# A change to a kernel

A Trainium2 kernel in raw Bass. Each change is traced through the code before it is run; then its result is given, and at the end why.

## The inputs

From the reference program:

~~~python
kernel_name = 'mk_conv_seq_d4_conv_nhwc96_r2_2deded'
~~~

The reference program's inputs, by name, type and shape:

~~~text
x: float32 [8, 64, 64, 48]
L0_conv_w_qkv: float32 [48, 144]
L0_conv_b_qkv: float32 [144]
L0_conv_w_ln: float32 [48, 48]
L0_conv_b_ln: float32 [48]
L0_conv_bn_gamma: float32 [48]
L0_conv_bn_beta: float32 [48]
L0_conv_bn_mean: float32 [48]
L0_conv_bn_var: float32 [48]
L0_conv_w1: float32 [1, 1, 96, 96]
L0_conv_b1: float32 [96]
L0_conv_w2: float32 [3, 3, 96, 96]
L0_conv_b2: float32 [96]
L0_conv_w3: float32 [1, 1, 96, 48]
L0_conv_b3: float32 [48]
L1_conv_dw_kernel: float32 [3, 3, 1, 48]
L1_conv_dw_bias: float32 [48]
L1_conv_pw_kernel: float32 [1, 1, 48, 48]
L1_conv_pw_bias: float32 [48]
L1_conv_gamma: float32 [48]
L1_conv_beta: float32 [48]
L1_conv_moving_mean: float32 [48]
L1_conv_moving_var: float32 [48]
L2_conv_Wr: float32 [48, 4]
L2_conv_br: float32 [4]
L2_conv_Wpw: float32 [4, 48, 192]
L2_conv_bpw: float32 [4, 192]
L2_conv_Wdw: float32 [4, 3, 3, 192]
L2_conv_bdw: float32 [4, 192]
L2_conv_Wpwl: float32 [4, 192, 48]
L2_conv_bpwl: float32 [4, 48]
L2_conv_g1: float32 [192]
L2_conv_b1: float32 [192]
L2_conv_m1: float32 [192]
L2_conv_v1: float32 [192]
L2_conv_g2: float32 [192]
L2_conv_b2: float32 [192]
L2_conv_m2: float32 [192]
L2_conv_v2: float32 [192]
L2_conv_g3: float32 [48]
L2_conv_b3: float32 [48]
L2_conv_m3: float32 [48]
L2_conv_v3: float32 [48]
L3_conv_dw_kernel: float32 [3, 3, 1, 48]
L3_conv_dw_bias: float32 [48]
L3_conv_pw_kernel: float32 [1, 1, 48, 48]
L3_conv_pw_bias: float32 [48]
L3_conv_gamma: float32 [48]
L3_conv_beta: float32 [48]
L3_conv_moving_mean: float32 [48]
L3_conv_moving_var: float32 [48]
~~~

## The kernel

This version passes the check below. Parts that the changes do not touch are left out, as marked.

~~~python
from contextlib import ExitStack
import concourse.bass as bass
from concourse import mybir
F32 = mybir.dt.float32
F32R = mybir.dt.float32r
ALU = mybir.AluOpType
ACT = mybir.ActivationFunctionType
AX = mybir.AxisListType
IMAGES, H, W, C = 8, 64, 64, 48
C2 = 2 * C
TOKENS = H * W
PAIRS = H // 2
HALF = TOKENS // 2
WQ = 4
RUN = W // WQ
EXPERTS = 4
M = 192
M1 = 128
M2 = M - M1
TAPS = 9
WP = W + 2
BANK = 512
CHUNKS = TOKENS // BANK
PCHUNKS = HALF // BANK
ROWS = BANK // W
Q_AT, X_AT, K_AT, TOK = 0, C, 2 * C, 3 * C + 1
SUMS = 2 * C + 1
BN_EPS = 1e-3
SLOPE = 0.2
L0, L1, L3, L2 = 0, 1, 2, 3
Z_VAR, Z_GAMMA, Z_MEAN, Z_BETA, Z_BLN, Z_B3, Z_B2 = range(7)
Z_ROWS = 7
T_VAR, T_GAMMA, T_MEAN, T_BETA = 0, 3, 6, 9
T_DWB1, T_PWB1, T_DWB3, T_PWB3 = 12, 13, 14, 15
T_S1, T_S3, T_BPWL = 16, 28, 40
T_ROWS = 44
U_VAR, U_GAMMA, U_MEAN, U_BETA, U_BPW, U_BDW, U_WDW = 0, 2, 4, 6, 8, 12, 16
U_ROWS = U_WDW + EXPERTS * TAPS
Y_DW, Y_DWB, Y_B1, Y_B3 = 0, 2 * TAPS, 2 * TAPS + 2, 2 * TAPS + 4
Y_ALL = Y_B3 + 1
E_BOTTOM, E_OTHER, E_ALL = M1, M1 + M2, M1 + 3 * M2
BEHIND = 128 - C2
APART = C2 - BEHIND
B_COPIES, WT_COPIES, X2_COPIES = 7, 16, 4
X_LOADS = 3 * WQ
Y1_BUFFERS = 3
class Ring:
    def __init__(self, banks, readers, first_free=False):
        assert len(readers) % 2 == 0
        self.banks, self.readers, self.first_free = banks, readers, first_free
    def bank(self, k):
        return self.banks[k % 2]
    def take(self, pe, image, k):
        sem, each, nth = self.readers[k - 2]
        if k >= 2:
            pe.wait_ge(sem, image * each + nth)
        elif not self.first_free and (not isinstance(image, int) or image > 0):
            pe.wait_ge(sem, image * each)
        return self.banks[k % 2]
class Chain:
    def __init__(self, sem, each):
        self.sem, self.each = sem, each
    def begin(self, engine, image):
        self.engine, self.image, self.k = engine, image, 0
    def __call__(self, instruction):
        instruction.then_inc(self.sem, 1)
        self.k += 1
        self.engine.wait_ge(self.sem, self.image * self.each + self.k)
    def end(self):
        assert self.k == self.each, self.k
def columns(ap, offset, dims):
    return bass.AP(ap.tensor, ap.offset + offset, [list(ap.ap[0])] + [list(d) for d in dims])
def twice(row_ap):
    (rs, rn), (es, en) = row_ap.ap
    return bass.AP(row_ap.tensor, row_ap.offset, [[rs, rn], [0, 2], [es, en]])
def conv_chain_kernel(nc, a, out):
    ctx = ExitStack()
    with ctx:
        def sb(name, shape, dt=F32):
            return ctx.enter_context(nc.sbuf_tensor(name, shape, dt))
        def sem(name):
            return ctx.enter_context(nc.semaphore(name))
        def row(name):
            return a[name].rearrange("(o n) -> o n", o=1)
# ... lines 85 to 121 left out
        y1 = sb("y1", [C2, Y1_BUFFERS, BANK])
        y1_parts = sb("y1_parts", [128, 2, H + 2, WP], F32R)
        y1_h, y1_l = (y1_parts[0:C2, part, :, :] for part in range(2))
# ... lines 125 to 141 left out
        def scratch(partitions, width):
            at = scratch_used[0]
            scratch_used[0] += width
            assert scratch_used[0] <= (H + 2) * WP
            return h1a_flat[0:partitions, at:at + width]
        tab0, tab96, tab192 = scratch(Z_ROWS, C2), scratch(T_ROWS, C2), scratch(U_ROWS, M)
        wqkv, wln, w1a, w1b = scratch(C + 1, 3 * C), scratch(C, C), scratch(C, C2), scratch(C2 + 1, C2)
# ... lines 149 to 153 left out
        wt_beside = {n: [ot[0:C2, (2 * k + part) * 3 * C2:(2 * k + part + 1) * 3 * C2].rearrange("p (k o) -> p k o", k=3)
                         for part in range(2)] for k, n in enumerate((L1, L3))}
        w2_f, wt_f = scratch(C2, TAPS * C2), scratch(C2, 6 * C2)
        banks = [ctx.enter_context(nc.psum_tensor(f"bank{n}", [128, BANK], F32)) for n in range(8)]
        norm_loaded = sem("norm_loaded")
        first_loaded, w2_loaded, loaded = sem("first_loaded"), sem("w2_loaded"), sem("loaded")
        wt_placed = sem("wt_placed")
        cleared, masks_ready = sem("cleared"), sem("masks_ready")
        prep_pe, prep_dve, prep_act = (sem(n) for n in ("prep_pe", "prep_dve", "prep_act"))
        x_loaded = sem("x_loaded")
        xt_done, qk_done, g_done, m2_done, xqt_done = (sem(n) for n in ("xt_done", "qk_done", "g_done", "m2_done", "xqt_done"))
        conv1_done, conv2_done, w3_done, l1_done = (sem(n) for n in ("conv1_done", "conv2_done", "w3_done", "l1_done"))
        rw_done, expand_done, project_done, l3_done, outt_done = (sem(n) for n in ("rw_done", "expand_done", "project_done", "l3_done", "outt_done"))
        xcm_ready, squared, q4_ready, root_q, root_k = (sem(n) for n in ("xcm_ready", "squared", "q4_ready", "root_q", "root_k"))
        norm_q, norm_k = sem("norm_q"), sem("norm_k")
        u_ready, q_scaled, k_scaled = sem("u_ready"), sem("q_scaled"), sem("k_scaled")
        gt_ready, w1_ready = sem("gt_ready"), sem("w1_ready")
        xq_ready, y1_linear, y1_max, y1h_ready, y1l_ready, y1l_last = (
            sem(n) for n in ("xq_ready", "y1_linear", "y1_max", "y1h_ready", "y1l_ready", "y1l_last"))
        y2_slope, y2_ready, v_ready, ah1_ready, al1_ready = (sem(n) for n in ("y2_slope", "y2_ready", "v_ready", "ah1_ready", "al1_ready"))
        b_copied = {n: (sem(f"b{n}_first_copied"), sem(f"b{n}_rest_copied")) for n in (L1, L3)}
        x2_ready, x2h_ready, x2l_ready, x2_copied = (sem(n) for n in ("x2_ready", "x2h_ready", "x2l_ready", "x2_copied"))
        mean_ready, rwz_ready, rw_ready = (sem(n) for n in ("mean_ready", "rwz_ready", "rw_ready"))
        tap1_ready = sem("tap1_ready")
        diag_ready, taps_done = sem("diag_ready"), sem("taps_done")
        h1b_ready, h1a_ready, h2_ready = (sem(n) for n in ("h1b_ready", "h1a_ready", "h2_ready"))
        v3_ready, ah3_ready, al3_ready = (sem(n) for n in ("v3_ready", "ah3_ready", "al3_ready"))
        sync_waits = sem("sync_waits")
        outc_ready, ot_ready, stored = sem("outc_ready"), sem("ot_ready"), sem("stored")
        attn_chain, attn2_chain = Chain(sem("attn_chain"), 5), Chain(sem("attn2_chain"), 2)
        weight_chain = Chain(sem("weight_chain"), 11)
        rk_ready, mean_sum, pc_ready = sem("rk_ready"), sem("mean_sum"), sem("pc_ready")
        project_weight_chain = Chain(sem("project_weight_chain"), 4)
        tap_step = sem("tap_step")
        A_XT, A_QK, A_G, A_M2, A_XQ = 0, 4, 12, 13, 14
        ring_a = Ring(banks[0:2], [(xcm_ready, 4, n + 1) for n in range(4)]
                      + [(squared, 16, 2 * n + 2) for n in range(8)]
                      + [(gt_ready, 2, 2), (w1_ready, 1, 1)]
                      + [(xq_ready, CHUNKS, n + 1) for n in range(CHUNKS)])
        B_W3, B_L1, B_RW, B_HALO, B_E = 0, 4, 8, 9, 10
        ring_b = Ring(banks[2:4], [(v_ready, PCHUNKS, n + 1) for n in range(PCHUNKS)]
                      + [(x2_ready, PCHUNKS, n + 1) for n in range(PCHUNKS)]
                      + [(rwz_ready, 1, 1), (h1b_ready, 6, 2)]
                      + [(h1b_ready, 6, n + 3) for n in range(4)] + [(h1a_ready, 8, n + 1) for n in range(8)])
        C_1, C_2 = 0, 8
        ring_c = Ring(banks[4:6], [(y1_linear, CHUNKS, n + 1) for n in range(CHUNKS)]
                      + [(y2_ready, CHUNKS, n + 1) for n in range(CHUNKS)])
        D_P, D_L3, D_OUT = 0, 4, 8
        ring_d = Ring(banks[6:8], [(ah3_ready, PCHUNKS, n + 1) for n in range(PCHUNKS)]
                      + [(outc_ready, PCHUNKS, n + 1) for n in range(PCHUNKS)]
                      + [(ot_ready, 4, n + 1) for n in range(4)], first_free=True)
        UNIT_ROWS = 2 * ROWS
        OTHER_UNITS = PAIRS // UNIT_ROWS
        UNITS = OTHER_UNITS + H // UNIT_ROWS
        FIRST_STEPS, PAIR_STEPS = 2 * TAPS, 2 * (TAPS - 1)
        TAP_STEPS = FIRST_STEPS + (UNITS - 2) // 2 * PAIR_STEPS
        BY_CONV1, BY_CONV2, BY_PROJECT = 0, CHUNKS, 2 * CHUNKS
        steps_at = (0, 1, 1, 1, 0, 1, 0, 0) + (8, 5, 5, 5, 5, 4, 4, 4) + (1, 1, 1, 3)
        assert sum(steps_at) == TAP_STEPS
        def unit(n):
            if n < OTHER_UNITS:
                r0 = n * UNIT_ROWS
                return h1b, dwb[:, r0:r0 + UNIT_ROWS, :], 1, r0
            r0 = (n - OTHER_UNITS) * UNIT_ROWS
            return h1a, dwa[:, r0:r0 + UNIT_ROWS, :], 0, r0
        def tap_input(n, t):
            src, _, _, r0 = unit(n)
            return src[:, r0 + t // 3:r0 + t // 3 + UNIT_ROWS, t % 3:t % 3 + W]
        def tap_of_step(s):
            if s < FIRST_STEPS:
                return s % 2, s // 2
            pair, rest = divmod(s - FIRST_STEPS, PAIR_STEPS)
            return 2 + 2 * pair + rest % 2, 1 + rest // 2
        def last_step(n):
            return FIRST_STEPS + n // 2 * PAIR_STEPS - 1 + n % 2
        def finished_at(place):
            done = sum(steps_at[:place])
            return [n for n in range(UNITS) if done < last_step(n) <= done + steps_at[place]]
        PE_UNITS = (2, 3)
        PE_CHUNKS = len(PE_UNITS) * UNIT_ROWS * W // BANK
        PE_BANKS = (0, 1, 4, 5)
        tap_diag = tok[:, :, :, :].rearrange("p b i c -> p (b i c)")[:, 0:TAPS * 128]
        loads, first_loads = [], []
        def load(dst, src):
            loads.append((dst, src))
        def both(table, r0, rows, src):
            return table[r0:r0 + rows, :].rearrange("r (a c) -> r a c", a=2), twice(src)
# ... lines 241 to 250 left out
        NORM_LOADS = 9
# ... lines 252 to 261 left out
        for r0, name in ((T_S1, "L1_conv_dw_kernel"), (T_S3, "L3_conv_dw_kernel")):
            dw = a[name].rearrange("h w o c -> h (w o) c")
            for g, (even, odd) in enumerate(((1, 2), (0, 1), (None, 0), (2, None))):
                for par, kh in enumerate((even, odd)):
                    if kh is not None:
                        load(tab96[r0 + 3 * g:r0 + 3 * g + 3, par * C:(par + 1) * C], dw[kh])
# ... lines 268 to 279 left out
        br_row = row("L2_conv_br")
        load(br[:, :], bass.AP(br_row.tensor, br_row.offset, [[0, 128], [1, EXPERTS]]))
        for r0, name in ((U_VAR, "L2_conv_v1"), (U_VAR + 1, "L2_conv_v2"), (U_GAMMA, "L2_conv_g1"),
                         (U_GAMMA + 1, "L2_conv_g2"), (U_MEAN, "L2_conv_m1"), (U_MEAN + 1, "L2_conv_m2"),
                         (U_BETA, "L2_conv_b1"), (U_BETA + 1, "L2_conv_b2")):
            load(tab192[r0:r0 + 1, :], row(name))
        for r0, rows, src in ((U_BPW, EXPERTS, a["L2_conv_bpw"]), (U_BDW, EXPERTS, a["L2_conv_bdw"]),
                              (U_WDW, EXPERTS * TAPS, a["L2_conv_Wdw"].rearrange("e h w m -> (e h w) m"))):
            load(tab192[r0:r0 + rows, :], src)
        cleared_tiles = [w1b, tab96, w3eo]
        def y1_tokens(k):
            return columns(y1[:, :, :], (k % Y1_BUFFERS) * BANK, [[WQ, PAIRS], [1, WQ], [128, 4]])
        def y1_view(tile, k):
            par, i0 = k // 4, 4 * (k % 4)
            return columns(tile[:, :, :], (1 + par) * WP + 1 + i0, [[2 * WP, PAIRS], [RUN, WQ], [1, 4]])
        def tokens(at, outer=()):
            return columns(tok[:, :, :, :], at, [*outer, [TOK, 2 * RUN], [1, C]])
        def token(par, i, at, n):
            return tok[:, par, i, at:at + n]
        def after(engine, semaphore, value):
            if not isinstance(value, int) or value > 0:
                engine.wait_ge(semaphore, value)
        marks = {}
        H1B_WRITES, H1A_WRITES = 6, 8
        POOL_CHUNKS = CHUNKS - 1
        BEFORE = -1
        expand_beside = {BEFORE: (0, 1), 7: (), 8: (9, 10, 11), **{k: (k + 2,) for k in range(7)}}
        block = ctx.enter_context(nc.Block())
        @block.vector
        def _(dve):
            for n, tile in enumerate(cleared_tiles):
                nc.vector.memset(tile[:], 0.0).then_inc(cleared, 1)
            steps = [0]
            def step(instruction, name=None):
                instruction.then_inc(prep_dve, 1)
                steps[0] += 1
                dve.wait_ge(prep_dve, steps[0])
                if name is not None:
                    marks[name] = steps[0]
# ... lines 319 to 328 left out
            def fold_norm(inv, shift, gamma, mean, beta):
                step(nc.vector.reciprocal(inv, inv))
                step(nc.vector.tensor_tensor(inv, inv, gamma, ALU.mult))
                step(nc.vector.tensor_tensor(shift, inv, mean, ALU.mult))
                step(nc.vector.tensor_tensor(shift, beta, shift, ALU.subtract))
# ... lines 334 to 375 left out
            def prepare_norms():
                dve.wait_ge(prep_pe, 10)
                step(nc.vector.tensor_copy(col96[:, :], banks[7][0:C2, 0:T_ROWS]))
                step(nc.vector.tensor_copy(colm[:, :, :], banks[6][:, 0:2 * 64].rearrange("p (c u) -> p c u", c=2)[:, :, 0:U_ROWS]), "columns")
                step(nc.vector.tensor_scalar_add(inv96[:, L1:], col96[:, T_VAR:T_VAR + 3], BN_EPS))
                step(nc.vector.tensor_scalar_add(invm[:, :, :], colm[:, :, U_VAR:U_VAR + 2], BN_EPS), "variances")
# ... lines 382 to 442 left out
            def norms_end(image):
                attn2_chain.begin(dve, image)
                dve.wait_ge(root_q, image + 1)
                attn2_chain(nc.vector.reciprocal(r[:, 0, :], s2[:, 0, :]))
                attn2_chain(nc.vector.tensor_tensor(r[:, 0, :], r[:, 0, :], u[:, 0, :], ALU.mult))
                q = tokens(Q_AT)
                nc.vector.tensor_tensor(q, q, columns(r[:, :, :], 0, [[1, 2 * RUN], [0, C]]), ALU.mult).then_inc(q_scaled, 1)
                attn2_chain.end()
            def sums_out(image):
                bank = ring_a.bank(A_G)
                dve.wait_ge(g_done, image + 1)
                nc.vector.tensor_copy(gt[:, :], bank[0:SUMS, 0:C]).then_inc(gt_ready, 1)
                nc.vector.tensor_tensor(gm[:, :], bank[0:SUMS, 0:C], gram_mask[:, :], ALU.mult).then_inc(gt_ready, 1)
            def conv1_weights(image):
                bank = ring_a.bank(A_M2)
                dve.wait_ge(m2_done, image + 1)
                nc.vector.tensor_scalar_max(rk[:, :], bank[0:C, C2:C2 + 1], 1e-12).then_inc(norm_k, 1)
                dve.wait_ge(root_k, image + 1)
                nc.vector.reciprocal(rk[:, :], rk[:, :]).then_inc(rk_ready, 1)
                dve.wait_ge(rk_ready, image + 1)
                nc.vector.tensor_scalar(w1_cur[0:C, :], bank[0:C, 0:C2], rk[:, 0:1], None, ALU.mult).then_inc(w1_ready, 1)
            def depthwise_at(image, place, steps=slice(None)):
                if image is not None:
                    done = sum(steps_at[:place])
                    chosen = range(done, done + steps_at[place])[steps]
                    depthwise(image, chosen.start, chosen.stop)
            def depthwise(image, s0, s1, skipped=0):
                for s in range(s0, s1):
# ... lines 471 to 476 left out
                    if n >= 2 and t == 1:
                        dve.wait_ge(tap1_ready, (UNITS - 2) * image + n - 1 - (len(PE_UNITS) if skipped else 0))
                    if t == 0:
                        nc.vector.tensor_scalar(dst, tap_input(n, 0), weight, dyn[:, Y_DWB + c:Y_DWB + c + 1],
                                                ALU.mult, ALU.add).then_inc(tap_step, 1)
                    else:
                        dve.wait_ge(tap_step, TAP_STEPS * image + s - 1 - skipped)
                        nc.vector.scalar_tensor_tensor(out=dst, in0=tap_input(n, t), scalar=weight,
                                                       in1=dst, op0=ALU.mult, op1=ALU.add).then_inc(tap_step, 1)
            def halo_out(f):
                bank = ring_b.bank(B_HALO)
                dve.wait_ge(expand_done, 13 * f + 1)
                for n, (half, r) in enumerate(((slice(0, M2), PAIRS + 1), (slice(M2, M1), 0))):
                    nc.vector.tensor_scalar(h1b[half, r, 1:W + 1], bank[half, n * W:(n + 1) * W],
                                            dyn[half, Y_B1 + 1:Y_B1 + 2], 0.0, ALU.add, ALU.max).then_inc(h1b_ready, 1)
            def h1b_rows(f, n):
                par, g = n % 2, n // 2
                r0 = 1 + 2 * ROWS * g + par
                dve.wait_ge(expand_done, 13 * f + n + 2)
                nc.vector.tensor_scalar(h1b[:, r0:r0 + 2 * ROWS - 1:2, 1:W + 1],
                                        ring_b.bank(B_E + n)[:, :].rearrange("p (j w) -> p j w", w=W),
                                        dyn[:, Y_B1 + 1:Y_B1 + 2], 0.0, ALU.add, ALU.max).then_inc(h1b_ready, 1)
            def conv1_out(image, f):
                if image is not None:
                    after(dve, l3_done, PCHUNKS * (image - 1))
                    after(dve, x2_copied, 16 * X2_COPIES * image)
                if f is not None:
                    halo_out(f)
                for k in range(BEFORE, CHUNKS + 1):
                    for n in expand_beside[k] if f is not None else ():
                        if n < 4:
                            h1b_rows(f, n)
                    if k < 1 or image is None:
                        continue
                    depthwise_at(f, BY_CONV1 + k - 1)
                    dve.wait_ge(y1_linear, CHUNKS * image + k)
                    buffer = (k - 1) % Y1_BUFFERS
                    nc.vector.scalar_tensor_tensor(out=y1[:, buffer, :], in0=y1[:, buffer, :], scalar=SLOPE,
                                                   in1=y1[:, buffer, :], op0=ALU.mult, op1=ALU.max).then_inc(y1_max, 1)
                if image is not None:
                    dve.wait_ge(y1h_ready, CHUNKS * image + CHUNKS)
                    nc.vector.tensor_tensor(y1_view(y1_l, CHUNKS - 1), y1_tokens(CHUNKS - 1),
                                            y1_view(y1_h, CHUNKS - 1).bitcast(F32), ALU.subtract).then_inc(y1l_last, 1)
            def conv2_out(f, back):
                for k in range(CHUNKS):
                    low = k // 2 - 1 if k >= 3 and k % 2 == 1 else None
                    if low is None:
                        depthwise_at(back, BY_CONV2 + k)
                    else:
                        depthwise_at(back, BY_CONV2 + k, steps=slice(0, 1))
                        l1_low_part(f, low)
                        depthwise_at(back, BY_CONV2 + k, steps=slice(1, None))
                    dve.wait_ge(y2_slope, CHUNKS * f + k + 1)
                    dst = y2[(k // 2) % 2][:, (k % 2) * BANK:(k % 2 + 1) * BANK]
                    nc.vector.scalar_tensor_tensor(out=dst, in0=ring_c.bank(C_2 + k)[0:C2, :],
                                                   scalar=col0[:, Z_B2:Z_B2 + 1], in1=dst,
                                                   op0=ALU.add, op1=ALU.max).then_inc(y2_ready, 1)
                    if k >= 2 and k % 2 == 0:
                        w3_out(f, k // 2 - 1)
            def w3_out(f, m):
                dve.wait_ge(w3_done, PCHUNKS * f + m + 1)
                if m >= 2:
                    dve.wait_ge(ah1_ready, PCHUNKS * f + m - 1)
                x_in = columns(xcm[0:C2, :], m * ROWS * WQ, [[1, ROWS * WQ], [128, RUN]])
                nc.vector.scalar_tensor_tensor(
                    out=v[:, m % 2, :].rearrange("p (a b) -> p a b", b=RUN),
                    in0=ring_b.bank(B_W3 + m)[0:C2, :].rearrange("p (a b) -> p a b", b=RUN),
                    scalar=col0[:, Z_B3:Z_B3 + 1], in1=x_in, op0=ALU.add, op1=ALU.add).then_inc(v_ready, 1)
            def l1_low_part(f, m):
                dve.wait_ge(ah1_ready, PCHUNKS * f + m + 1)
                low_part(a_h[L1], a_l[L1], v, m).then_inc(al1_ready, 1)
            def low_part(hi, lo, src, m):
                rows = slice(m * ROWS + 1, (m + 1) * ROWS + 1)
                return nc.vector.scalar_tensor_tensor(
                    out=lo[:, rows, 1:W + 1], in0=src[:, m % 2, :].rearrange("p (j w) -> p j w", w=W), scalar=0.0,
                    in1=hi[:, rows, 1:W + 1].bitcast(F32), op0=ALU.max, op1=ALU.subtract)
            def l3_low_part(b, m):
                dve.wait_ge(v3_ready, PCHUNKS * b + m + 1)
                dve.wait_ge(ah3_ready, PCHUNKS * b + m + 1)
                low_part(a_h[L3], a_l[L3], v, m).then_inc(al3_ready, 1)
            def x2_low_part(f, m):
                dve.wait_ge(x2h_ready, PCHUNKS * f + m + 1)
                rows = slice(m * ROWS, (m + 1) * ROWS)
                nc.vector.tensor_tensor(x2_l[:, rows, :], y1[:, m % 2, :].rearrange("p (j w) -> p j w", w=W),
                                        x2_h[:, rows, :].bitcast(F32), ALU.subtract).then_inc(x2l_ready, 1)
            def mean_out(f):
                dve.wait_ge(x2_ready, PCHUNKS * f + PCHUNKS)
                nc.vector.tensor_reduce(mean[:, :], msum[:, :], axis=AX.X, op=ALU.add).then_inc(mean_sum, 1)
                dve.wait_ge(mean_sum, f + 1)
                nc.vector.tensor_scalar(mean_b[:, :], ones[0:C2, :], mean[:, 0:1], 1.0 / TOKENS, ALU.mult, ALU.mult)\
                    .then_inc(mean_ready, 1)
            def route(f):
                dve.wait_ge(rw_done, f + 1)
                nc.vector.tensor_tensor(rwz[:, :], ring_b.bank(B_RW)[:, 0:EXPERTS], br[:, :], ALU.add).then_inc(rwz_ready, 1)
            def mix(chain, dst, src):
                chain(nc.vector.tensor_scalar(dst, src[:, 0, :], rw[0:dst.shape[0], 0:1], None, ALU.mult))
                for e in range(1, EXPERTS):
                    chain(nc.vector.scalar_tensor_tensor(out=dst, in0=src[:, e, :], scalar=rw[0:dst.shape[0], e:e + 1],
                                                         in1=dst, op0=ALU.mult, op1=ALU.add))
# ... lines 576 to 644 left out
        def wait(sp, semaphore, value):
            if not isinstance(value, int) or value > 0:
                sp.wait_ge(semaphore, value)
                sp.sem_inc(sync_waits, 1)
        def x_rows(image):
            return a["x"][image].rearrange("(j b) (q i) c -> b q j i c", b=2, q=WQ)
        def load_x(sp, image):
            src = x_rows(image)
            wait(sp, xqt_done, CHUNKS * image)
            for n in range(2 * WQ):
                par, q = n % 2, n // 2
                sp.dma_start(tok[q::WQ, par, :, X_AT:X_AT + C], src[par, q]).then_inc(x_loaded, 16)
            for q in range(WQ):
                sp.dma_start(tok[q::WQ, 1, :, Q_AT:Q_AT + C], src[0, q]).then_inc(x_loaded, 16)
        def copy_beside(sp, n, half):
            r0, rows = half * PAIRS // 2, PAIRS // 2
# ... lines 661 to 673 left out
        def copy_x2(sp, f):
            wait(sp, x2h_ready, PCHUNKS * f + PCHUNKS)
            wait(sp, x2l_ready, PCHUNKS * f + PCHUNKS)
            wait(sp, project_done, PCHUNKS * f)
            for par in range(2):
                for n, src in enumerate((x2_h, x2_l)):
                    sp.dma_start(x2[par][n * C:(n + 1) * C, :].bitcast(F32).rearrange("p (j w) -> p j w", w=W),
                                 src[par * C:(par + 1) * C, :, :].bitcast(F32)).then_inc(x2_copied, 16)
        def store(sp, image):
            wait(sp, ot_ready, 4 * image + 4)
            dst = out[image].rearrange("(j b) (q i) c -> q j b (i c)", b=2, q=WQ)
            for q in range(WQ):
                sp.dma_start(dst[q], ot[q::WQ, :].rearrange("p (b n) -> p b n", b=2)).then_inc(stored, 16)
        def beside_l1(sp, f):
            for half in range(2):
                chunks = 3 + half
                wait(sp, ah1_ready, PCHUNKS * f + chunks)
                wait(sp, al1_ready, PCHUNKS * f + chunks)
                wait(sp, conv2_done, CHUNKS * f + 3 + 2 * half)
                copy_beside(sp, L1, half)
        def beside_l3(sp, b, l1_images):
            for half in range(2):
                wait(sp, l1_done, PCHUNKS * l1_images - 2 + 2 * half)
                chunks = 3 + half
                wait(sp, ah3_ready, PCHUNKS * b + chunks)
                wait(sp, al3_ready, PCHUNKS * b + chunks)
                copy_beside(sp, L3, half)
        @block.sync
        def _(sp):
# ... lines 703 to 719 left out
            def iteration(f, attn, back):
                if attn is not None:
                    load_x(sp, attn)
                beside_l1(sp, f)
                if back is not None:
                    beside_l3(sp, back, f + 1)
                copy_x2(sp, f)
                if back is not None:
                    store(sp, back)
# ... lines 729 to 733 left out
            store(sp, IMAGES - 1)
            sp.wait_ge(stored, 16 * WQ * IMAGES)
        @block.gpsimd
        def _(pool):
            nc.gpsimd.memset(ident[:, :], 0.0).then_inc(masks_ready, 1)
            nc.gpsimd.memset(gram_mask[:, :], 0.0).then_inc(masks_ready, 1)
            pool.wait_ge(masks_ready, 2)
            nc.gpsimd.affine_select(out=ident[:, :], in_=ident[:, :], compare_op=ALU.not_equal, fill=1.0,
                                    base=0, pattern=[[-1, 128]], channel_multiplier=1).then_inc(masks_ready, 1)
            nc.gpsimd.affine_select(out=gram_mask[:, :], in_=gram_mask[:, :], compare_op=ALU.not_equal, fill=1.0,
                                    base=-C, pattern=[[-1, C]], channel_multiplier=1).then_inc(masks_ready, 1)
            def scale_k(image):
                pool.wait_ge(squared, 16 * image + 16)
                pool.wait_ge(u_ready, image + 1)
                k = tokens(K_AT)
                nc.gpsimd.tensor_tensor(k, k, columns(u[:, :, :], 2 * RUN, [[1, 2 * RUN], [0, C]]), ALU.mult).then_inc(k_scaled, 1)
            def split_y1(image):
                for k in range(POOL_CHUNKS):
                    pool.wait_ge(y1h_ready, CHUNKS * image + k + 1)
                    nc.gpsimd.tensor_tensor(y1_view(y1_l, k), y1_tokens(k), y1_view(y1_h, k).bitcast(F32),
                                            ALU.subtract).then_inc(y1l_ready, 1)
            scale_k(0)
            split_y1(0)
            with pool.Fori(1, IMAGES) as image:
                scale_k(image)
                split_y1(image)
        @block.tensor
        def _(pe):
            pe.wait_ge(norm_loaded, 16 * NORM_LOADS)
            pe.wait_ge(masks_ready, 4)
            nc.tensor.transpose(banks[0][0:C2, 0:Z_ROWS], tab0[:, :], ident[0:Z_ROWS, 0:Z_ROWS]).then_inc(prep_pe, 1)
            pe.wait_ge(prep_dve, marks["bn_fold"])
# ... lines 766 to 775 left out
            def prepare_columns():
                pe.wait_ge(loaded, 16 * len(loads))
                nc.tensor.transpose(banks[7][0:C2, 0:T_ROWS], tab96[:, :], ident[0:T_ROWS, 0:T_ROWS]).then_inc(prep_pe, 1)
                nc.tensor.transpose(banks[6][:, 0:U_ROWS], tab192[:, 0:M1], ident[0:U_ROWS, 0:U_ROWS]).then_inc(prep_pe, 1)
                for half in range(2):
                    nc.tensor.matmul(banks[6][half * M2:(half + 1) * M2, 64:64 + U_ROWS], tab192[:, M1:M],
                                     ident[0:U_ROWS, 0:U_ROWS], start=True, stop=True).then_inc(prep_pe, 1)
            def prepare_biases():
                pe.wait_ge(prep_dve, marks["columns"])
                for n, (layer, t) in enumerate(((L1, T_DWB1), (L3, T_DWB3))):
                    nc.tensor.matmul(banks[7][0:C2, 64 + n:65 + n], pw[layer][0:C, :], col96[0:C, t:t + 1],
                                     start=True, stop=True).then_inc(prep_pe, 1)
            def transpose_x(image, chunks):
                for n in chunks:
                    if n == 0:
                        pe.wait_ge(x_loaded, 16 * X_LOADS * (image + 1))
                    bank = ring_a.take(pe, image, A_XT + n)
                    for m in range(4):
                        i = 4 * n + m
                        last = nc.tensor.transpose(bank[0:C2, m * 128:(m + 1) * 128],
                                                   token(1, i, Q_AT, C2), ident[:, :])
                    last.then_inc(xt_done, 1)
            def attention_scores(image):
                for n in range(8):
                    bank = ring_a.take(pe, image, A_QK + n)
                    if n % 2 == 0:
                        pe.wait_ge(xcm_ready, 4 * image + n // 2 + 1)
                    for m in range(2):
                        i = 2 * n + m
                        last = nc.tensor.matmul(bank[:, m * 2 * C2:(m + 1) * 2 * C2], xcm[:, i * 128:(i + 1) * 128],
                                                qkw[:, :], start=True, stop=True)
                    last.then_inc(qk_done, 1)
            def attention_sums(image):
                bank = ring_a.take(pe, image, A_G)
                pe.wait_ge(k_scaled, image + 1)
                for par in range(2):
                    for i in range(RUN):
                        first, final = par == 0 and i == 0, par == 1 and i == RUN - 1
                        last = nc.tensor.matmul(bank[0:SUMS, 0:C], token(par, i, X_AT, SUMS), token(par, i, K_AT, C),
                                                start=first, stop=final)
                last.then_inc(g_done, 1)
            def attention_weights(image):
                bank = ring_a.take(pe, image, A_M2)
                pe.wait_ge(gt_ready, 2 * image + 2)
                nc.tensor.matmul(bank[0:C, 0:C2], gt[:, :], wva_aug[:, :], start=True, stop=True)
                nc.tensor.matmul(bank[0:C, C2:C2 + 1], gm[:, :], ones[0:SUMS, 0:1], start=True, stop=True).then_inc(m2_done, 1)
            def conv1(image, f):
                for k in range(BEFORE, CHUNKS + 1):
# ... lines 824 to 832 left out
                    if image is not None and k > 0:
                        if k == 1:
                            pe.wait_ge(w1_ready, image + 1)
                        bank = ring_c.take(pe, image, C_1 + k - 1)
                        pe.wait_ge(xq_ready, CHUNKS * image + k)
                        nc.tensor.matmul(bank[0:C2, :], w1_cur[:, :], xq[:, (k - 1) % 2, :], start=True, stop=True)\
                            .then_inc(conv1_done, 1)
                    for n in expand_beside[k] if f is not None else ():
                        expand(f, n)
            def conv2(image):
                for k in range(CHUNKS):
                    bank = ring_c.take(pe, image, C_2 + k)
                    for n, (wgt, src) in enumerate(((w2_h, y1_h), (w2_l, y1_h), (w2_h, y1_l))):
                        if k == 0 and n == 0:
                            pe.wait_ge(y1h_ready, CHUNKS * image + CHUNKS)
                        if k == 0 and n == 2:
                            pe.wait_ge(y1l_ready, POOL_CHUNKS * image + POOL_CHUNKS)
                            pe.wait_ge(y1l_last, image + 1)
                        for t in range(TAPS):
                            rows, cols = slice(k * ROWS + t // 3, k * ROWS + t // 3 + ROWS), slice(t % 3, t % 3 + W)
# ... lines 853 to 857 left out
            def w3(image, m):
                bank = ring_b.take(pe, image, B_W3 + m)
                pe.wait_ge(y2_ready, CHUNKS * image + 2 * m + 2)
                rows = y2[m % 2].rearrange("p (j b w) -> p j b w", b=2, w=W)
                for par in range(2):
                    last = nc.tensor.matmul(bank[0:C2, :], w3eo[:, par, :], rows[:, :, par, :], start=par == 0, stop=par == 1)
                last.then_inc(w3_done, 1)
# ... lines 865 to 878 left out
            def routing(image):
                bank = ring_b.take(pe, image, B_RW)
                pe.wait_ge(mean_ready, image + 1)
                nc.tensor.matmul(bank[:, 0:EXPERTS], mean_b[:, :], wr[:, :], start=True, stop=True).then_inc(rw_done, 1)
            def expand_rows(out_ap, at, par, rows, start, stop):
                src = x2[par][:, rows.start * W:rows.stop * W]
                nc.tensor.matmul(out_ap, ew_h[:, at:at + M1], src, start=start, stop=False)
                return nc.tensor.matmul(out_ap, ew_l[:, at:at + M1], src, start=False, stop=stop)
            def expand_halo(image):
                pe.wait_ge(weight_chain.sem, weight_chain.each * (image + 1))
                pe.wait_ge(x2_copied, 16 * X2_COPIES * (image + 1))
                bank = ring_b.take(pe, image, B_HALO)
                half = PAIRS // 2
                expand_rows(bank[:, 0:W], E_OTHER, 0, slice(half, half + 1), True, True)
                expand_rows(bank[:, W:2 * W], E_BOTTOM, 1, slice(half - 1, half), True, True).then_inc(expand_done, 1)
            def expand(image, n):
                bank = ring_b.take(pe, image, B_E + n)
                par, g = n % 2, (n if n < 4 else n - 4) // 2
                parts = (((E_OTHER, g), (E_BOTTOM, g + 2)) if n < 4 else ((0, g),))
                for part, (at, g) in enumerate(parts):
                    last = expand_rows(bank[:, :], at, par, slice(g * ROWS, (g + 1) * ROWS), part == 0, part == len(parts) - 1)
                last.then_inc(expand_done, 1)
            def last_taps(image):
                pe.wait_ge(diag_ready, TAPS)
                for n, b in enumerate(PE_BANKS):
                    pe.wait_ge(h1a_ready, H1A_WRITES * image + 2 * (((n + 1) * ROWS + 1) // (2 * ROWS) + 1))
                    for t in range(TAPS):
                        r0 = n * ROWS + t // 3
                        last = nc.tensor.matmul(banks[b][:, :], tap_diag[:, t * 128:(t + 1) * 128],
                                                h1a[:, r0:r0 + ROWS, t % 3:t % 3 + W], start=t == 0, stop=t == TAPS - 1)
                    last.then_inc(taps_done, 1)
# ... lines 910 to 930 left out
            def out_tokens(image):
                for n in range(4):
                    bank = ring_d.take(pe, image, D_OUT + n)
                    if n == 0:
                        pe.wait_ge(outc_ready, PCHUNKS * image + PCHUNKS)
                    for m in range(4):
                        i = 4 * n + m
                        last = nc.tensor.transpose(bank[:, m * C2:(m + 1) * C2], outc[:, i::RUN], ident[0:C2, 0:C2])
                    last.then_inc(outt_done, 1)
            def l1(image, chunks):
                pair_conv(image, L1, ring_b, B_L1, l1_done, chunks)
            def l3(image):
                pair_conv(image, L3, ring_d, D_L3, l3_done, range(PCHUNKS))
# ... lines 944 to 996 left out
        def _(act):
# ... lines 998 to 1000 left out
            def x_out(image, chunks):
                for n in chunks:
                    act.wait_ge(xt_done, 4 * image + n + 1)
                    nc.scalar.activation(xcm[0:C2, n * BANK:(n + 1) * BANK], ring_a.bank(A_XT + n)[0:C2, :], ACT.Copy)\
                        .then_inc(xcm_ready, 1)
            def scores_out(image):
                for n in range(8):
                    act.wait_ge(qk_done, 8 * image + n + 1)
                    src = ring_a.bank(A_QK + n)[:, 0:4 * C2].rearrange("p (m b s c) -> p m b s c", m=2, b=2, s=2)
                    for s, at in enumerate((Q_AT, K_AT)):
                        dst = columns(tok[:, :, :, :], 2 * n * TOK + at, [[TOK, 2], [RUN * TOK, 2], [1, C]])
                        nc.scalar.activation(dst, src[:, :, :, s, :], ACT.Square).then_inc(squared, 1)
            def fourth_powers(image):
                act.wait_ge(squared, 16 * image + 16)
                nc.scalar.activation(q4.rearrange("p (n c) -> p n c", c=C), tokens(Q_AT), ACT.Square).then_inc(q4_ready, 1)
            def root_of_q(image):
                act.wait_ge(norm_q, image + 1)
                nc.scalar.activation(s2[:, 0, :], s2[:, 0, :], ACT.Sqrt).then_inc(root_q, 1)
            def root_of_k(image):
                act.wait_ge(norm_k, image + 1)
                nc.scalar.activation(rk[:, :], rk[:, :], ACT.Sqrt, scale=float(TOKENS)).then_inc(root_k, 1)
            def conv1_high(image, f):
                for k in range(BEFORE, CHUNKS + 1):
                    if image is not None and 0 <= k < CHUNKS:
                        act.wait_ge(xqt_done, CHUNKS * image + k + 1)
                        if k >= 2:
                            act.wait_ge(conv1_done, CHUNKS * image + k - 1)
                        nc.scalar.activation(xq[0:C2, k % 2, :], ring_a.bank(A_XQ + k)[0:C2, :], ACT.Copy).then_inc(xq_ready, 1)
                    if image is not None and k > 0:
                        act.wait_ge(conv1_done, CHUNKS * image + k)
                        if k > Y1_BUFFERS:
                            act.wait_ge(y1l_ready, POOL_CHUNKS * image + k - Y1_BUFFERS)
                        else:
                            after(act, y1l_last, image)
                        nc.scalar.activation(y1[:, (k - 1) % Y1_BUFFERS, :], ring_c.bank(C_1 + k - 1)[0:C2, :], ACT.Copy)\
                            .then_inc(y1_linear, 1)
                    if image is not None and k > 1:
                        y1_high_part(image, k - 2)
                    for i, n in enumerate(expand_beside[k] if f is not None else ()):
                        if n >= 4:
                            h1a_rows(f, n)
                        if k == CHUNKS and i == 0 and image is not None:
                            y1_high_part(image, CHUNKS - 1)
                if f is None:
                    y1_high_part(image, CHUNKS - 1)
            def y1_high_part(image, k):
                act.wait_ge(y1_max, CHUNKS * image + k + 1)
                nc.scalar.activation(y1_view(y1_h, k), y1_tokens(k), ACT.Copy).then_inc(y1h_ready, 1)
            def first_tap(image, n):
                _, dst, c, _ = unit(n)
                if n == PE_UNITS[0]:
                    act.wait_ge(h1a_ready, H1A_WRITES * (image + 1))
                nc.scalar.activation(dst, tap_input(n, 0), ACT.Identity, bias=dyn[:, Y_DWB + c:Y_DWB + c + 1],
                                     scale=dyn[:, Y_DW + c * TAPS:Y_DW + c * TAPS + 1]).then_inc(tap1_ready, 1)
            def finish_unit(image, n, skipped=0):
                _, dst, _, _ = unit(n)
                act.wait_ge(tap_step, TAP_STEPS * image + last_step(n) - skipped)
                nc.scalar.activation(dst, dst, ACT.Relu).then_inc(h2_ready, 1)
            def conv2_slope(f, back):
                if back is not None:
                    first_tap(back, 2)
                    first_tap(back, 3)
                for k in range(CHUNKS):
                    act.wait_ge(conv2_done, CHUNKS * f + k + 1)
                    after(act, w3_done, PCHUNKS * f + k // 2 - 1)
                    nc.scalar.activation(y2[(k // 2) % 2][:, (k % 2) * BANK:(k % 2 + 1) * BANK],
                                         ring_c.bank(C_2 + k)[0:C2, :], ACT.Identity, bias=b2s[:, 0:1], scale=SLOPE)\
                        .then_inc(y2_slope, 1)
                    if back is not None:
                        for n in {2: (4,), 3: (5,)}.get(k, ()):
                            first_tap(back, n)
                        for n in finished_at(BY_CONV2 + k):
                            finish_unit(back, n)
                    if k >= 2 and k % 2 == 0:
                        l1_high_part(f, k // 2 - 1)
            def l1_high_part(f, m):
                act.wait_ge(v_ready, PCHUNKS * f + m + 1)
                high_part(a_h[L1], v, m).then_inc(ah1_ready, 1)
            def high_part(hi, src, m):
                return nc.scalar.activation(hi[:, m * ROWS + 1:(m + 1) * ROWS + 1, 1:W + 1],
                                            src[:, m % 2, :].rearrange("p (j w) -> p j w", w=W), ACT.Relu)
            def project_affine(b, l1_images, m):
                act.wait_ge(project_done, PCHUNKS * b + m + 1)
                if m < 2:
                    act.wait_ge(al1_ready, PCHUNKS * l1_images + m - 1)
                else:
                    act.wait_ge(al3_ready, PCHUNKS * b + m - 1)
                src, bias = ring_d.bank(D_P + m)[0:C2, :], dyn[0:C2, Y_B3:Y_B3 + 1]
                nc.scalar.activation(v[:, m % 2, :], src, ACT.Relu, bias=bias).then_inc(v3_ready, 1)
                nc.scalar.activation(a_h[L3][:, m * ROWS + 1:(m + 1) * ROWS + 1, 1:W + 1],
                                     src.rearrange("p (j w) -> p j w", w=W), ACT.Relu, bias=bias).then_inc(ah3_ready, 1)
            def l1_out(f, chunks):
                for m in chunks:
                    act.wait_ge(l1_done, PCHUNKS * f + m + 1)
                    if m >= 2:
                        act.wait_ge(x2l_ready, PCHUNKS * f + m - 1)
                    x2_m = y1[:, m % 2, :]
                    nc.scalar.activation(x2_m, ring_b.bank(B_L1 + m)[0:C2, :], ACT.Identity,
                                         bias=conv_bias[:, 0:1], scale=inv96[:, L1:L1 + 1],
                                         accum_out=msum[:, m:m + 1]).then_inc(x2_ready, 1)
                    act.wait_ge(x2_ready, PCHUNKS * f + m + 1)
                    nc.scalar.activation(x2_h[:, m * ROWS:(m + 1) * ROWS, :], x2_m.rearrange("p (j w) -> p j w", w=W), ACT.Copy)\
                        .then_inc(x2h_ready, 1)
            def route(f):
                act.wait_ge(rwz_ready, f + 1)
                nc.scalar.activation(rw[:, :], rwz[:, :], ACT.Sigmoid).then_inc(rw_ready, 1)
            def l3_out(b, chunks):
                for m in chunks:
                    act.wait_ge(l3_done, PCHUNKS * b + m + 1)
                    nc.scalar.activation(outc[:, m * BANK:(m + 1) * BANK], ring_d.bank(D_L3 + m)[0:C2, :], ACT.Identity,
                                         bias=conv_bias[:, 1:2], scale=inv96[:, L3:L3 + 1]).then_inc(outc_ready, 1)
            def tokens_out(b):
                for n in range(4):
                    act.wait_ge(outt_done, 4 * b + n + 1)
                    src = ring_d.bank(D_OUT + n)[:, 0:4 * C2].rearrange("p (i b c) -> p b i c", b=2, c=C)
                    dst = columns(ot, 4 * n * C, [[RUN * C, 2], [C, 4], [1, C]])
                    nc.scalar.activation(dst, src, ACT.Copy).then_inc(ot_ready, 1)
            def h1a_rows(f, n):
                par, g = n % 2, (n - 4) // 2
                r0 = 1 + 2 * ROWS * g + par
                act.wait_ge(expand_done, 13 * f + n + 2)
                nc.scalar.activation(h1a[:, r0:r0 + 2 * ROWS - 1:2, 1:W + 1],
                                     ring_b.bank(B_E + n)[:, :].rearrange("p (j w) -> p j w", w=W), ACT.Relu,
                                     bias=dyn[:, Y_B1:Y_B1 + 1]).then_inc(h1a_ready, 1)
            def iteration(f, attn, back):
# ... lines 1126 to 1151 left out
                    l3_out(back, (0, 1))
                if attn is not None:
                    root_of_q(attn)
                if back is not None:
                    l3_out(back, (2, 3))
                    tokens_out(back)
                if attn is not None:
                    root_of_k(attn)
                act.wait_ge(weight_chain.sem, weight_chain.each * (f + 1))
                for t in range(TAPS) if attn is None else ():
                    nc.scalar.activation(tap_diag[:, t * 128:(t + 1) * 128], ident[:, :], ACT.Copy,
                                         scale=dyn[:, Y_DW + t:Y_DW + t + 1]).then_inc(diag_ready, 1)
                conv1_high(attn, f)
            x_out(0, range(4))
            scores_out(0)
            fourth_powers(0)
            root_of_q(0)
            root_of_k(0)
            conv1_high(0, None)
            act.wait_ge(prep_dve, marks["variances"])
            nc.scalar.activation(inv96[:, L1:], inv96[:, L1:], ACT.Sqrt).then_inc(prep_act, 1)
            nc.scalar.activation(invm[:, :, :], invm[:, :, :], ACT.Sqrt).then_inc(prep_act, 1)
            act.wait_ge(prep_dve, marks["pairs"])
            iteration(0, 1, None)
            with act.Fori(1, IMAGES - 1) as f:
                iteration(f, f + 1, f - 1)
            iteration(IMAGES - 1, None, IMAGES - 2)
            act.wait_ge(h1a_ready, H1A_WRITES * IMAGES)
            for n in range(OTHER_UNITS + len(PE_UNITS), UNITS):
                first_tap(IMAGES - 1, n)
            for n in range(OTHER_UNITS):
                finish_unit(IMAGES - 1, n)
            for n, b in enumerate(PE_BANKS):
                act.wait_ge(taps_done, n + 1)
                nc.scalar.activation(dwa[:, n * ROWS:(n + 1) * ROWS, :], banks[b][:, :].rearrange("p (j w) -> p j w", w=W),
# ... lines 1187 to 1193 left out
def kernel(**inputs):
# ... lines 1195 to 1200 left out
    for name, value in inputs.items():
        value = _np.ascontiguousarray(value)
        arrays[f"in_{name}_dram"] = value
        args[name] = nc.dram_tensor(f"in_{name}_dram", value.shape, _mybir.dt.from_np(value.dtype), kind="ExternalInput").ap()
    out = nc.dram_tensor("out_dram", (IMAGES, H, W, C), _mybir.dt.float32, kind="ExternalOutput").ap()
# ... lines 1206 to 1208 left out
~~~

## The check

Each version is built for the chip and then run in the instruction-level simulator with its race detector on. The run must end, and the outputs must be finite and agree with the reference within bounds. A version can fail by a data race, a semaphore race, a deadlock, NaN or inf, wrong values, a read of memory that it has not written, or a refusal by the build. The simulator fills memory that was never written with NaN and refuses most reads of bytes that still belong to an earlier tile.

## Change 1, to the kernel above

~~~diff
--- before.py
+++ after.py
@@ -168,8 +168,8 @@
         norm_q, norm_k = sem("norm_q"), sem("norm_k")
         u_ready, q_scaled, k_scaled = sem("u_ready"), sem("q_scaled"), sem("k_scaled")
         gt_ready, w1_ready = sem("gt_ready"), sem("w1_ready")
-        xq_ready, y1_linear, y1_max, y1h_ready, y1l_ready, y1l_last = (
-            sem(n) for n in ("xq_ready", "y1_linear", "y1_max", "y1h_ready", "y1l_ready", "y1l_last"))
+        xq_ready, y1_slope, y1_max, y1h_ready, y1l_ready, y1l_last = (
+            sem(n) for n in ("xq_ready", "y1_slope", "y1_max", "y1h_ready", "y1l_ready", "y1l_last"))
         y2_slope, y2_ready, v_ready, ah1_ready, al1_ready = (sem(n) for n in ("y2_slope", "y2_ready", "v_ready", "ah1_ready", "al1_ready"))
         b_copied = {n: (sem(f"b{n}_first_copied"), sem(f"b{n}_rest_copied")) for n in (L1, L3)}
         x2_ready, x2h_ready, x2l_ready, x2_copied = (sem(n) for n in ("x2_ready", "x2h_ready", "x2l_ready", "x2_copied"))
@@ -196,7 +196,7 @@
                       + [(rwz_ready, 1, 1), (h1b_ready, 6, 2)]
                       + [(h1b_ready, 6, n + 3) for n in range(4)] + [(h1a_ready, 8, n + 1) for n in range(8)])
         C_1, C_2 = 0, 8
-        ring_c = Ring(banks[4:6], [(y1_linear, CHUNKS, n + 1) for n in range(CHUNKS)]
+        ring_c = Ring(banks[4:6], [(y1_max, CHUNKS, n + 1) for n in range(CHUNKS)]
                       + [(y2_ready, CHUNKS, n + 1) for n in range(CHUNKS)])
         D_P, D_L3, D_OUT = 0, 4, 8
         ring_d = Ring(banks[6:8], [(ah3_ready, PCHUNKS, n + 1) for n in range(PCHUNKS)]
@@ -289,6 +289,8 @@
         cleared_tiles = [w1b, tab96, w3eo]
         def y1_tokens(k):
             return columns(y1[:, :, :], (k % Y1_BUFFERS) * BANK, [[WQ, PAIRS], [1, WQ], [128, 4]])
+        def bank_tokens(bank):
+            return columns(bank, 0, [[WQ, PAIRS], [1, WQ], [128, 4]])
         def y1_view(tile, k):
             par, i0 = k // 4, 4 * (k % 4)
             return columns(tile[:, :, :], (1 + par) * WP + 1 + i0, [[2 * WP, PAIRS], [RUN, WQ], [1, 4]])
@@ -509,11 +511,13 @@
                     if k < 1 or image is None:
                         continue
                     depthwise_at(f, BY_CONV1 + k - 1)
-                    dve.wait_ge(y1_linear, CHUNKS * image + k)
-                    buffer = (k - 1) % Y1_BUFFERS
-                    nc.vector.scalar_tensor_tensor(out=y1[:, buffer, :], in0=y1[:, buffer, :], scalar=SLOPE,
-                                                   in1=y1[:, buffer, :], op0=ALU.mult, op1=ALU.max).then_inc(y1_max, 1)
+                    dve.wait_ge(y1_slope, CHUNKS * image + k)
+                    bank, buffer = ring_c.bank(C_1 + k - 1)[0:C2, :], (k - 1) % Y1_BUFFERS
+                    nc.vector.tensor_tensor(y1_view(y1_h, k - 1), bank_tokens(bank), y1_tokens(k - 1), ALU.max).then_inc(y1h_ready, 1)
+                    dve.wait_ge(y1h_ready, CHUNKS * image + k)
+                    nc.vector.tensor_tensor(y1[:, buffer, :], bank, y1[:, buffer, :], ALU.max).then_inc(y1_max, 1)
                 if image is not None:
+                    dve.wait_ge(y1_max, CHUNKS * image + CHUNKS)
                     dve.wait_ge(y1h_ready, CHUNKS * image + CHUNKS)
                     nc.vector.tensor_tensor(y1_view(y1_l, CHUNKS - 1), y1_tokens(CHUNKS - 1),
                                             y1_view(y1_h, CHUNKS - 1).bitcast(F32), ALU.subtract).then_inc(y1l_last, 1)
@@ -750,6 +754,7 @@
             def split_y1(image):
                 for k in range(POOL_CHUNKS):
                     pool.wait_ge(y1h_ready, CHUNKS * image + k + 1)
+                    pool.wait_ge(y1_max, CHUNKS * image + k + 1)
                     nc.gpsimd.tensor_tensor(y1_view(y1_l, k), y1_tokens(k), y1_view(y1_h, k).bitcast(F32),
                                             ALU.subtract).then_inc(y1l_ready, 1)
             scale_k(0)
@@ -1019,7 +1024,7 @@
             def root_of_k(image):
                 act.wait_ge(norm_k, image + 1)
                 nc.scalar.activation(rk[:, :], rk[:, :], ACT.Sqrt, scale=float(TOKENS)).then_inc(root_k, 1)
-            def conv1_high(image, f):
+            def conv1_slope(image, f):
                 for k in range(BEFORE, CHUNKS + 1):
                     if image is not None and 0 <= k < CHUNKS:
                         act.wait_ge(xqt_done, CHUNKS * image + k + 1)
@@ -1032,20 +1037,11 @@
                             act.wait_ge(y1l_ready, POOL_CHUNKS * image + k - Y1_BUFFERS)
                         else:
                             after(act, y1l_last, image)
-                        nc.scalar.activation(y1[:, (k - 1) % Y1_BUFFERS, :], ring_c.bank(C_1 + k - 1)[0:C2, :], ACT.Copy)\
-                            .then_inc(y1_linear, 1)
-                    if image is not None and k > 1:
-                        y1_high_part(image, k - 2)
-                    for i, n in enumerate(expand_beside[k] if f is not None else ()):
+                        nc.scalar.activation(y1[:, (k - 1) % Y1_BUFFERS, :], ring_c.bank(C_1 + k - 1)[0:C2, :], ACT.Copy, scale=SLOPE)\
+                            .then_inc(y1_slope, 1)
+                    for n in expand_beside[k] if f is not None else ():
                         if n >= 4:
                             h1a_rows(f, n)
-                        if k == CHUNKS and i == 0 and image is not None:
-                            y1_high_part(image, CHUNKS - 1)
-                if f is None:
-                    y1_high_part(image, CHUNKS - 1)
-            def y1_high_part(image, k):
-                act.wait_ge(y1_max, CHUNKS * image + k + 1)
-                nc.scalar.activation(y1_view(y1_h, k), y1_tokens(k), ACT.Copy).then_inc(y1h_ready, 1)
             def first_tap(image, n):
                 _, dst, c, _ = unit(n)
                 if n == PE_UNITS[0]:
@@ -1161,13 +1157,13 @@
                 for t in range(TAPS) if attn is None else ():
                     nc.scalar.activation(tap_diag[:, t * 128:(t + 1) * 128], ident[:, :], ACT.Copy,
                                          scale=dyn[:, Y_DW + t:Y_DW + t + 1]).then_inc(diag_ready, 1)
-                conv1_high(attn, f)
+                conv1_slope(attn, f)
             x_out(0, range(4))
             scores_out(0)
             fourth_powers(0)
             root_of_q(0)
             root_of_k(0)
-            conv1_high(0, None)
+            conv1_slope(0, None)
             act.wait_ge(prep_dve, marks["variances"])
             nc.scalar.activation(inv96[:, L1:], inv96[:, L1:], ACT.Sqrt).then_inc(prep_act, 1)
             nc.scalar.activation(invm[:, :, :], invm[:, :, :], ACT.Sqrt).then_inc(prep_act, 1)
~~~

### Trace

1. The hunks in order.
   - Semaphore `y1_linear` is renamed `y1_slope`.
   - `ring_c` entries 0..7 are released by `y1_max` instead of `y1_linear` (banks 4 and 5).
   - New helper `bank_tokens(bank)`: dims [4,32],[1,4],[128,4] over a PSUM bank.
   - `conv1_out`: DVE waits `y1_slope`, writes `y1_h` from bank and `y1`, waits `y1h_ready`, then writes `y1` = max(bank, `y1`) and increments `y1_max`. The last chunk gains a wait on `y1_max`.
   - `split_y1`: Pool gains a wait on `y1_max`.
   - `conv1_high` becomes `conv1_slope`: ACT writes `SLOPE * bank` into `y1`. `y1_high_part`, its wait on `y1_max` and its `y1h_ready` increment go away.
   - Two call sites are renamed.

2. Arithmetic. Formerly y1 = max(0.2x, x) from a copy; now ACT produces 0.2x and DVE takes max(x, 0.2x) against the bank. Both the `y1_h` write and the `y1` write use the same two inputs, because the first DVE instruction reads `y1` before the second replaces it, and `dve.wait_ge(y1h_ready, CHUNKS * image + k)` separates them. `y1_l` is then y1 − `y1_h`, as before. `y1_h` is a slice of the F32R tile `y1_parts`; DVE already writes its sibling `y1_l` there by `tensor_tensor`, so a DVE result of that dtype is not new.

3. Operand legality. Each DVE max has one PSUM input (bank) and one SBUF input (`y1`). The Trainium skill's PSUM page allows a VectorE instruction at most one PSUM tensor input, which holds. All operands start at partition 0 and have 96 partitions. `ACT.Copy` with a scale already occurs in the `tap_diag` lines. Pool still touches only SBUF.

4. Indices. `bank_tokens` reaches at most 4·31 + 3 + 128·3 = 511, inside one 512-word bank. `y1_tokens(k-1)` has the same dims at offset ((k−1)%3)·512, so element pairs agree. `y1_view(y1_h, k - 1)` has dims 32×4×4, the same order and count as the old ACT copy. `bank` is a slice with `tensor`, `offset` and `ap`, which `columns` needs.

5. Is `ring_c` still safe? Chunk 0 lands in bank 4 and chunk 2 reuses it: PE waits `readers[0]`, `y1_max` ≥ 8·image + 1. That increment belongs to the second DVE read, issued after the first one completed (the `y1h_ready` wait) and after ACT's read (the `y1_slope` wait). All three readers of the bank are covered. Chunk 7 waits for `y1_max` 6, and `conv2` chunk 0 (k = 8) for `readers[6]`, `y1_max` 7; both are reachable. ACT and DVE reading PSUM together would be a bank conflict only on the same bank: DVE on chunk j starts after ACT's read of j, and ACT's chunk j+2 needs `conv1_done`, which needs `y1_max` of j. Chunk j+1 is in the other bank. No conflict.

6. Are the three `y1` buffers safe? At k = 4, chunk 3 goes to buffer 0; ACT waits `y1l_ready` 1, so Pool has read chunk 0, and Pool itself waited `y1_max` 1, so DVE's write precedes. At k = 8, chunk 7 goes to buffer 1 and waits for `y1l_ready` 5, which is chunk 4, also buffer 1. For k ≤ 3 of the next image, `after(act, y1l_last, image)` covers DVE's conv1 accesses of the previous image; Pool's reads of chunks 5 and 6 are behind PE's `y1l_ready` wait in `conv2`, whose `conv2_done` ACT waits in `conv2_slope`. Pool's chunk k read now follows the final `y1` write through `pool.wait_ge(y1_max, ...)`. DVE's own chunk 7 subtract waits `y1_max` 8 and `y1h_ready` 8.

7. `y1_h` has a new writer engine. Does DVE come after every earlier user of those bytes? PE's `conv2` reads of the previous image: DVE's `conv2_out` waits `y2_slope` for all 8 chunks, each issued after `conv2_done`. Pool's reads of the old `y1_h` precede `y1l_ready`, which PE waited. The placement of `x2_h`, `x2_l` and the beside copies is left out, so overlap with `y1_parts` must be allowed for. `conv1_out` begins with `after(dve, l3_done, PCHUNKS * (image - 1))` and `after(dve, x2_copied, 16 * X2_COPIES * image)`. For f = 3, image = 4: `l3_done` ≥ 12 covers images 0..2, all that have run; `x2_copied` ≥ 256 covers images 0..3. `l1` is covered because `x2_low_part` waits `x2h_ready`, which follows `l1_done`. Those waits reach the new write, since it follows them on the same queue. Initial clearing of the borders is left out; the printed lines show no conflicting interior writer for image 0.

8. What went with the removed ACT waits? ACT no longer waits `y1_max` in conv1. Its later instructions before `conv2_done` are `h1a_rows`, ordered by `expand_done`, and `first_tap`, which waits `h1a_ready` at unit 2 and uses `dyn` after the `weight_chain` wait. The earlier depthwise and project uses of `dwa` were awaited through `finish_unit`'s `tap_step` and `project_affine`'s `project_done`. `conv2_done` itself follows `y1l_last`, which DVE increments after `y1_max` 8. The ACT order is regained there. `iteration` is partly left out and is not relied on further.

9. Can the new waits form a cycle? At trip k, PE's conv1 chunk k−1 needs `y1_max` of chunk k−3, made by DVE in trip k−2 from ACT's slope of trip k−2. DVE's `h1b_rows` for expand k+2 needs PE's trip k, which needs no DVE trip later than k−1. PE's expand k+2 needs the reader of expand k, in an earlier trip. ACT at k = 4 needs Pool chunk 0, which needs DVE trip 1. At k = 8, ACT issues slope 7 and then rows 9, 10, 11; PE issues these expands after conv1 chunk 7. Every edge points back to an earlier trip or an earlier item of the same trip, so no cycle. `conv1` and `depthwise` are partly left out; the diff adds no wait in them.

10. Counts. `y1h_ready` gets 8 per image from DVE alone; PE's `CHUNKS * image + CHUNKS` and Pool's k + 1 match. `y1_max` gets 8, `y1_slope` 8, `y1l_ready` 7 and `y1l_last` 1. Each has one incrementing engine, so a wait has one meaning. No printed line still names `y1_linear` or `conv1_high`.

11. Weighing. The riskiest new access is DVE's write of `y1_h`, closed by the `l3_done` and `x2_copied` waits at the head of `conv1_out` and by `y2_slope`. The second is the longer hold on the PSUM bank, closed by `ring_c` moving to `y1_max`. No fault was found; the forecast is a pass, with the left-out aliasing and clearing lines as the remaining doubt.

Verdict before the run: it passes the check (chance of passing: 88 in 100).

### Result

The version passed the check.

## Why change 1 passed

A near version failed with a data race:

~~~text
RaceCondition: Single-core race (core 0)
WRITE(y1) without proper synchronization with prior op READ(y1) which is DVE instruction #67, but this WRITE is only synchronized with DVE instructions through #66.
Prior Instruction I-188 : DVE TensorTensor wait:S[y1_slope]>=1 out=[dt.float32r@y1_parts_set+67:[[8712, 96], [132, 32], [16, 4], [1, 4]]] in=[dt.float32@bank4_set:[[512, 96], [1, 128], [128, 4]], dt.float32@y1_set:[[1536, 96], [1, 128], [128, 4]]] op=AluOpType.max  update:S[y1h_ready]++1
[cut]
~~~

From that version to this one:

~~~diff
--- before.py
+++ after.py
@@ -515,4 +515,5 @@
                     bank, buffer = ring_c.bank(C_1 + k - 1)[0:C2, :], (k - 1) % Y1_BUFFERS
                     nc.vector.tensor_tensor(y1_view(y1_h, k - 1), bank_tokens(bank), y1_tokens(k - 1), ALU.max).then_inc(y1h_ready, 1)
+                    dve.wait_ge(y1h_ready, CHUNKS * image + k)
                     nc.vector.tensor_tensor(y1[:, buffer, :], bank, y1[:, buffer, :], ALU.max).then_inc(y1_max, 1)
                 if image is not None:
~~~

Two DVE maxima now share `y1`. The first reads `y1_tokens(k - 1)` and the bank to write `y1_h`; the second overwrites that `y1` buffer in place. Program order on DVE does not satisfy the race detector: the second instruction must wait for the first one's completion. `dve.wait_ge(y1h_ready, CHUNKS * image + k)` between them does that, since the first ends with `.then_inc(y1h_ready, 1)` and nothing else increments that semaphore.

The near version lacks only this line. Its message names a WRITE of `y1` against an earlier READ, DVE instruction #67, with the write synchronized only through #66; prior I-188 is the max that reads `bank4` and `y1` and updates `y1h_ready`. The writer is cut from the message, but the diff makes it very likely the `y1_max` instruction directly after. The rule applied is the message's. The skill's VectorE page measures same-engine read-after-write hazards without a semaphore, not this write-after-read; no chip run of it is shown.

In the passing kernel before the change, one in-place DVE instruction per chunk rewrote the `y1` buffer that ACT had filled, and ACT read it for `y1_h` only after `act.wait_ge(y1_max, ...)`, so no such pair existed. Another new order, Pool's read after the final `y1`, is held by `pool.wait_ge(y1_max, CHUNKS * image + k + 1)`.

The trace in hindsight. The forecast was right. Step 2 decided it: it noted that the first max must read `y1` before the second replaces it and quoted the `y1h_ready` wait. Step 5 used the same wait to show that the `y1_max` increment covers both bank reads. Step 11 ranked the `y1_h` write and the bank hold as riskiest and did not list this in-place overwrite, where the near version broke. One list is incomplete: step 8 names only `h1a_rows` and `first_tap` as ACT's later instructions before `conv2_done`, but after `conv1_slope(0, None)` the printed code also issues the two `ACT.Sqrt` activations on `inv96` and `invm`, behind `act.wait_ge(prep_dve, marks["variances"])`. Step 7 rested partly on left-out aliasing and border clearing, and steps 8 and 9 on partly left-out `iteration`, `conv1` and `depthwise`; the pass shows no race, deadlock or wrong value there in the simulator.

To carry over. When one engine's instruction is split so that a first one reads a buffer and the next overwrites it in place, check for a wait on the first one's completion semaphore between them, even on the same queue.
